# A change to a kernel

A Trainium2 kernel in Tile for eight cores. Each change is traced through the code before it is run; then its result is given, and at the end why.

## The inputs

From the reference program:

~~~python
kernel_name = 'mk_decoder_postln_d1_seqx_r4_7a6ce6'
~~~

The reference program's inputs, by name, type and shape, before any split over the cores:

~~~text
x: bfloat16 [4, 512, 256]
ctx_1024: bfloat16 [4, 512, 256]
L0_attn_Wq: bfloat16 [256, 256]
L0_attn_bq: bfloat16 [256]
L0_attn_Wk: bfloat16 [256, 256]
L0_attn_bk: bfloat16 [256]
L0_attn_Wv: bfloat16 [256, 256]
L0_attn_bv: bfloat16 [256]
L0_attn_Wo: bfloat16 [256, 256]
L0_attn_bo: bfloat16 [256]
L0_xattn_Wq: bfloat16 [256, 256]
L0_xattn_bq: bfloat16 [256]
L0_xattn_Wk: bfloat16 [256, 256]
L0_xattn_bk: bfloat16 [256]
L0_xattn_Wv: bfloat16 [256, 256]
L0_xattn_bv: bfloat16 [256]
L0_xattn_Wo: bfloat16 [256, 256]
L0_xattn_bo: bfloat16 [256]
L0_ffn_gate_w: bfloat16 [256, 8]
L0_ffn_gate_b: bfloat16 [8]
L0_ffn_w1: bfloat16 [8, 256, 1024]
L0_ffn_b1: bfloat16 [8, 1024]
L0_ffn_w2: bfloat16 [8, 1024, 256]
L0_ffn_b2: bfloat16 [8, 256]
L0_ffn_ws1: bfloat16 [256, 1024]
L0_ffn_bs1: bfloat16 [1024]
L0_ffn_ws2: bfloat16 [1024, 256]
L0_ffn_bs2: bfloat16 [256]
~~~

## The kernel

This version passes the check below. Parts that the changes do not touch are left out, as marked.

~~~python
import ml_dtypes
import numpy as np
from contextlib import ExitStack
import concourse.bass as bass
from concourse import mybir
from concourse.libnrt import PhysicalAddress, get_dma_mask_from_physical, logical_to_physical_core_id
F32 = mybir.dt.float32
BF = mybir.dt.bfloat16
U32 = mybir.dt.uint32
AF = mybir.ActivationFunctionType
ALU = mybir.AluOpType
AX = mybir.AxisListType
PE = mybir.EngineType.PE
ACT = mybir.EngineType.Activation
SP = mybir.EngineType.SP
DVE = mybir.EngineType.DVE
POOL = mybir.EngineType.Pool
NEG = -1e30
def input_shard_spec():
    return {
        "x": (("core_a", "core_b"), None, None),
        "ctx_1024": (("core_a", "core_b"), None, None),
    }
def _const_ident():
    return np.eye(128, dtype=np.float32).astype(ml_dtypes.bfloat16)
def _const_bf():
    k = np.arange(128)[:, None]
    q = np.arange(128)[None, :]
    utri = (k <= q).astype(np.float32)
    ones = np.ones((128, 128), np.float32)
    iota = np.tile(np.arange(1, 129, dtype=np.float32)[None, :], (128, 1))
    iota8 = np.tile(np.arange(8, dtype=np.float32)[None, :], (128, 1))
    even = ((np.arange(128) // 16) % 2 == 0).astype(np.float32)[:, None]
    return np.concatenate([utri, ones, iota, iota8, even, 1.0 - even], axis=1).astype(ml_dtypes.bfloat16)
def _const_mask():
    m = np.zeros((2, 128, 4, 256), np.float32)
    p = np.arange(128)
    for h in range(2):
        for t in range(2):
            qpos = ((3 - t) if h else t) * 128 + p
            for kb in range(4):
                kpos = kb * 128 + p
                m[h, :, kb, t * 128:(t + 1) * 128] = np.where(kpos[:, None] > qpos[None, :], NEG, 0.0)
    return m.reshape(2, 128, 1024).astype(ml_dtypes.bfloat16)
def kernel(tc, ins, outs):
    nc = tc.nc
    out = outs[0]
    V, S, T, G, P = nc.vector, nc.scalar, nc.tensor, nc.gpsimd, nc.sync
    id_d = nc.inline_tensor(_const_ident(), name="cident")
    cb_d = nc.inline_tensor(_const_bf(), name="cbf")
    cm_d = nc.inline_tensor(_const_mask(), name="cmask")
    with ExitStack() as es:
        sb = es.enter_context(tc.sbuf_pool(name="sb", bufs=1))
        wk = es.enter_context(tc.sbuf_pool(name="wk", bufs=2))
        order = ExitStack()
        es.enter_context(order)
        order.enter_context(tc.manual_schedule(engines={PE, ACT, SP}))
        pools = ExitStack()
        cur = {}
        def phase(name, n_big, n_sm):
            pools.close()
            cur["p"] = pools.enter_context(tc.psum_pool(name=name, bufs=1, reuse_waits="tile"))
            cur["n"] = (n_big, n_sm)
        def sm(name, dt=F32):
            return cur["p"].tile([128, 512 if dt is F32 else 1024], dt, name=name, tag="sm", bufs=cur["n"][1])
        def big(name):
            return cur["p"].tile([128, 2, 512], F32, name=name, tag="big", bufs=cur["n"][0])
        phase("psA", 0, 8)
        x = ins["x"]
        ctx = ins["ctx_1024"]
        def wview(key):
            return ins[key].rearrange("(c p) n -> p c n", p=128)
        def wtile(nm):
            return sb.tile([128, 2, 256], BF, name=nm)
        zz = sb.tile([128, 512], BF, name="zz")
        V.memset(zz[:], 0.0)
        def warm(n, w=512):
            pz = sm("pz")
            for _ in range(n):
                T.matmul(pz[:, 0:w], lhsT=zz[:, 0:128], rhs=zz[:, 0:w], start=True, stop=True, skip_group_check=True)
        warm(8)
        xs = sb.tile([128, 4, 256], BF, name="xs")
        P.dma_start(out=xs[:], in_=x[0, :, :].rearrange("(t p) n -> p t n", p=128))
        ident = sb.tile([128, 128], BF, name="ident")
        S.dma_start(out=ident[:], in_=id_d[:, :])
        wk1, wq1, wv1, wo1 = wtile("wk1"), wtile("wq1"), wtile("wv1"), wtile("wo1")
        S.dma_start(out=wk1[:], in_=wview("L0_attn_Wk"))
        S.dma_start(out=wq1[:], in_=wview("L0_attn_Wq"))
        S.preload_act_table_set("natural_log_exp_and_others")
        brow1 = sb.tile([6, 128], BF, name="brow1")
        for i, key in enumerate(("L0_attn_bk", "L0_attn_bq", "L0_attn_bv")):
            G.dma_start(out=brow1[2 * i:2 * i + 2, :], in_=ins[key].rearrange("(a b) -> a b", b=128))
        h_t = T.partition_id() % 2
        h_g = G.partition_id() % 2
        mask = sb.tile([128, 4, 256], BF, name="mask")
        G.dma_start(out=mask[:], in_=cm_d[bass.ds(h_g, 1), :, :].rearrange("a p (k n) -> (a p) k n", k=4))
        P.dma_start(out=wv1[:], in_=wview("L0_attn_Wv"))
        P.dma_start(out=wo1[:], in_=wview("L0_attn_Wo"))
        cs = sb.tile([128, 4, 256], BF, name="cs")
        P.dma_start(out=cs[:], in_=ctx[0, :, :].rearrange("(t p) n -> p t n", p=128))
        cb = sb.tile([128, 394], BF, name="cb")
        P.dma_start(out=cb[:], in_=cb_d[:, :])
        utri = cb[:, 0:128]
        ones = cb[:, 128:256]
        iota = cb[:, 256:384]
        iota8 = cb[:, 384:392]
        xw = sb.tile([128, 4, 2, 256], BF, name="xw")
        for i, key in enumerate(("L0_xattn_Wk", "L0_xattn_Wv", "L0_xattn_Wq", "L0_xattn_Wo")):
            P.dma_start(out=xw[:, i], in_=wview(key))
        brow2 = sb.tile([76, 128], BF, name="brow2")
        r = 0
        brofs = {}
        for key, n in (("L0_xattn_bk", 2), ("L0_xattn_bq", 2), ("L0_ffn_bs1", 8)):
            G.dma_start(out=brow2[r:r + n, :], in_=ins[key].rearrange("(a b) -> a b", b=128))
            brofs[key] = r
            r += n
        G.dma_start(out=brow2[r:r + 64, :], in_=ins["L0_ffn_b1"].rearrange("e (a b) -> (e a) b", b=128))
        brofs["L0_ffn_b1"] = r
        nb2 = r + 64
        xo = sb.tile([128, 2, 256], BF, name="xo")
        for t in range(2):
            G.dma_start(out=xo[:, t, :], in_=x[0, bass.ds(h_g * ((3 - 2 * t) * 128) + t * 128, 128), :])
        bo_b = sb.tile([128, 256], BF, name="bo_b")
        G.dma_start(out=bo_b[:], in_=ins["L0_attn_bo"].rearrange("(a n) -> a n", a=1).to_broadcast([128, 256]))
        orow = sb.tile([1, 3 * 256 + 8], BF, name="orow")
        for i, key in enumerate(("L0_xattn_bv", "L0_xattn_bo", "L0_ffn_bs2")):
            G.dma_start(out=orow[:, i * 256:(i + 1) * 256], in_=ins[key].rearrange("(a b) -> a b", a=1))
        G.dma_start(out=orow[:, 768:776], in_=ins["L0_ffn_gate_b"].rearrange("(a b) -> a b", a=1))
        gw = sb.tile([128, 2, 8], BF, name="gw")
        P.dma_start(out=gw[:], in_=wview("L0_ffn_gate_w"))
        b2 = sb.tile([8, 256], BF, name="b2")
        P.dma_start(out=b2[:], in_=ins["L0_ffn_b2"][:, :])
        ws1 = sb.tile([128, 2, 1024], BF, name="ws1")
        ws2 = sb.tile([128, 8, 256], BF, name="ws2")
        w1 = []
        w2 = []
        def moe_weight_loads(after):
            V.tensor_copy(out=ws1[0:1, 0, 0:1], in_=after)
            P.dma_start(out=ws1[:], in_=wview("L0_ffn_ws1"))
            P.dma_start(out=ws2[:], in_=ins["L0_ffn_ws2"].rearrange("(m p) n -> p m n", p=128))
            for e2 in range(4):
                a = sb.tile([128, 2, 2, 1024], BF, name=f"w1_{e2}")
                P.dma_start(out=a[:], in_=ins["L0_ffn_w1"][2 * e2:2 * e2 + 2].rearrange("e (c p) n -> p e c n", p=128))
                b = sb.tile([128, 2, 8, 256], BF, name=f"w2_{e2}")
                P.dma_start(out=b[:], in_=ins["L0_ffn_w2"][2 * e2:2 * e2 + 2].rearrange("e (m p) n -> p e m n", p=128))
                w1.extend([a[:, 0], a[:, 1]])
                w2.extend([b[:, 0], b[:, 1]])
        eps = sb.tile([128, 1], F32, name="eps")
        V.memset(eps[:], 1e-5)
        recv = sb.tile([128, 2, 2, 4, 256], BF, name="recv")
        V.memset(recv[:], 0.0)
        VE = sb.tile([128, 4, 257], BF, name="VE")
        V.memset(VE[:, :, 256:257], 1.0)
        V2 = sb.tile([128, 3, 16, 17], BF, name="V2")
        V.memset(V2[:, :, :, 16:17], 1.0)
        eo = sb.tile([128, 2], F32, name="eo")
        V.tensor_copy(out=eo[:], in_=cb[:, 392:394])
        xob = sb.tile([128, 2, 256], F32, name="xob")
        G.tensor_tensor(out=xob[:], in0=xo[:], in1=bo_b[:].unsqueeze(1).to_broadcast([128, 2, 256]), op=ALU.add)
        xT = sb.tile([128, 2, 512], BF, name="xT")
        for c in range(2):
            pt = sm("pt_x", BF)
            for t in range(4):
                T.transpose(pt[:, t * 128:(t + 1) * 128], xs[:, t, c * 128:(c + 1) * 128], ident[:])
            (S.copy if c else V.tensor_copy)(out=xT[:, c, :], in_=pt[:, 0:512])
        bcol1 = sb.tile([128, 6], F32, name="bcol1")
        pt = sm("pt_b1", BF)
        T.transpose(pt[:, 0:6], brow1[:, :], ident[0:6, 0:6])
        V.tensor_copy(out=bcol1[:], in_=pt[:, 0:6])
        KT = sb.tile([128, 2, 512], BF, name="KT")
        QT = sb.tile([128, 2, 256], BF, name="QT")
        VT = sb.tile([128, 2, 512], BF, name="VT")
        def proj512(w, dst, b0):
            for m in range(2):
                pk = sm("pk")
                for c in range(2):
                    T.matmul(pk[:], lhsT=w[:, c, m * 128:(m + 1) * 128], rhs=xT[:, c, :], start=c == 0, stop=c == 1)
                if m == 0:
                    V.tensor_scalar(out=dst[:, 0, :], in0=pk[:], scalar1=bcol1[:, b0:b0 + 1], scalar2=None, op0=ALU.add)
                else:
                    S.activation(out=dst[:, 1, :], in_=pk[:], func=AF.Identity, bias=bcol1[:, b0 + 1:b0 + 2])
        def blk(t):
            return h_t * ((3 - 2 * t) * 128) + t * 128
        proj512(wk1, KT, 0)
        for m in range(2):
            pq = sm("pq")
            for t in range(2):
                for c in range(2):
                    T.matmul(pq[:, t * 128:(t + 1) * 128], lhsT=wq1[:, c, m * 128:(m + 1) * 128],
                             rhs=xT[:, c, bass.ds(blk(t), 128)], start=c == 0, stop=c == 1)
            if m == 0:
                V.tensor_scalar(out=QT[:, 0, :], in0=pq[:, 0:256], scalar1=bcol1[:, 2:3], scalar2=None, op0=ALU.add)
            else:
                S.activation(out=QT[:, 1, :], in_=pq[:, 0:256], func=AF.Identity, bias=bcol1[:, 3:4])
        PT = sb.tile([128, 4, 256], BF, name="PT")
        for kb in range(4):
            if kb % 2 == 0:
                sc = sm("sc")
            o = sc[:, (kb % 2) * 256:(kb % 2) * 256 + 256]
            for m in range(2):
                T.matmul(o, lhsT=KT[:, m, kb * 128:(kb + 1) * 128], rhs=QT[:, m, :], start=m == 0, stop=False)
            T.matmul(o, lhsT=ident[:], rhs=mask[:, kb, :], start=False, stop=True)
            if kb % 2:
                S.activation(out=PT[:, kb - 1:kb + 1, :].rearrange("p k n -> p (k n)"), in_=sc[:], func=AF.Exp,
                             scale=1.0 / 16)
        cT = sb.tile([128, 2, 384], BF, name="cT")
        xwT = sb.tile([128, 4, 2, 256], BF, name="xwT")
        K2f = sb.tile([128, 2, 384], BF, name="K2f")
        K2 = [sb.tile([128, 2, 384], BF, name=f"K2_{par}") for par in range(2)]
        bcol = sb.tile([128, nb2], F32, name="bcol")
        def bc(key, i):
            o = brofs[key] + i
            return bcol[:, o:o + 1]
        def xw_transpose(i, eng):
            pt = sm("pt_w", BF)
            for ec in range(2):
                for fc in range(2):
                    o = ec * 256 + fc * 128
                    T.transpose(pt[:, o:o + 128], xw[:, i, fc, ec * 128:(ec + 1) * 128], ident[:])
            (V.tensor_copy if eng is V else S.copy)(out=xwT[:, i].rearrange("p c n -> p (c n)"), in_=pt[:, 0:512])
        proj512(wv1, VT, 4)
        for c in range(2):
            pt = sm("pt_c", BF)
            for t in range(3):
                T.transpose(pt[:, t * 128:(t + 1) * 128],
                            cs[:].rearrange("p t n -> p (t n)")[:, bass.ds(2 * blk(t) + c * 128, 128)], ident[:])
            V.tensor_copy(out=cT[:, c, :], in_=pt[:, 0:384])
        xw_transpose(0, V)
        xw_transpose(1, S)
        for t in range(4):
            if t % 2 == 0:
# ... lines 232 to 235 left out
            if t % 2:
                (S.copy if t == 3 else V.tensor_copy)(out=VE[:, t - 1:t + 1, 0:256],
                                                      in_=pv[:].rearrange("p (t n) -> p t n", t=2))
        pt = sm("pt_b", BF)
        T.transpose(pt[:, 0:nb2], brow2[:, :], ident[0:nb2, 0:nb2])
        V.tensor_copy(out=bcol[:], in_=pt[:, 0:nb2])
        for m in range(2):
            pk = sm("pk2")
            for c in range(2):
                T.matmul(pk[:, 0:384], lhsT=xwT[:, 0, c, m * 128:(m + 1) * 128], rhs=cT[:, c, :], start=c == 0, stop=c == 1)
            S.activation(out=K2f[:, m, :], in_=pk[:, 0:384], func=AF.Identity, bias=bc("L0_xattn_bk", m))
            for par in range(2):
                V.tensor_scalar(out=K2[par][:, m, :], in0=K2f[:, m, :], scalar1=eo[:, par:par + 1], scalar2=None, op0=ALU.mult)
        def ln_stats(xin, pfx):
            st = wk.tile([128, 6], F32, name="st", tag=f"st{pfx}")
            V.bn_stats(out=st[:], in_=xin)
            mv = wk.tile([128, 2], F32, name="mv", tag=f"mv{pfx}")
            V.bn_aggr(out=mv[:], in_=st[:])
            ln = wk.tile([128, 1], F32, name="ln", tag=f"ln{pfx}")
            S.activation(out=ln[:], in_=mv[:, 1:2], func=AF.Ln, bias=eps[:])
            rs = wk.tile([128, 1], F32, name="rs", tag=f"rs{pfx}")
            S.activation(out=rs[:], in_=ln[:], func=AF.Exp, scale=-0.5)
            return mv, rs
        def ln_apply(eng, o, xin, mv, rs):
            eng.tensor_scalar(out=o, in0=xin, scalar1=mv[:, 0:1], scalar2=rs[:], op0=ALU.subtract, op1=ALU.mult)
        x1f = sb.tile([128, 2, 256], F32, name="x1f")
        x1l = sb.tile([128, 2, 256], BF, name="x1l")
        x1b = sb.tile([128, 2, 256], BF, name="x1b")
        rsum = sb.tile([128, 66], F32, name="rsum")
        def self_pv(q, probs, ri, eng):
            po = sm("po")
            for k in range(4):
                T.matmul(po[:, 0:257], lhsT=probs(k), rhs=VE[:, k, :], start=k == 0, stop=k == 3)
            V.reciprocal(out=ri, in_=po[:, 256:257])
            xp = wk.tile([128, 256], F32, name="xp")
            V.scalar_tensor_tensor(out=xp[:], in0=po[:, 0:256], scalar=ri, in1=xob[:, q, :], op0=ALU.mult, op1=ALU.add)
            mv, rs = ln_stats(xp[:], "a")
            ln_apply(V, x1b[:, q, :], xp[:], mv, rs)
            ln_apply(eng, x1f[:, q, :], xp[:], mv, rs)
            eng.tensor_tensor(out=x1l[:, q, :], in0=x1f[:, q, :], in1=x1b[:, q, :], op=ALU.subtract)
        xw_transpose(2, S)
        for t in range(3):
            if t % 2 == 0:
                pv = sm("pv3")
            o = pv[:, (t % 2) * 256:(t % 2) * 256 + 256]
            for c in range(2):
                T.matmul(o, lhsT=cT[:, c, t * 128:(t + 1) * 128], rhs=xwT[:, 1, c, :], start=c == 0, stop=False)
            T.matmul(o, lhsT=ones[0:1, :], rhs=orow[:, 0:256], start=False, stop=True)
            if t == 1:
                S.copy(out=V2[:, 0:2, :, 0:16], in_=pv[:].rearrange("p (t h d) -> p t h d", d=16, t=2))
        S.copy(out=V2[:, 2, :, 0:16], in_=pv[:, 0:256].rearrange("p (h d) -> p h d", d=16))
        for q in range(2):
            self_pv(q, lambda k: PT[:, k, q * 128:(q + 1) * 128], rsum[:, 64 + q:65 + q], G)
        xw_transpose(3, V)
        moe_weight_loads(bcol[0:1, 0:1])
        def transpose256(src, name, pool=sb):
            dst = pool.tile([128, 2, 256], BF, name=name)
            for t in range(2):
                pt = sm("pt_" + name, BF)
                for c in range(2):
                    T.transpose(pt[:, c * 128:(c + 1) * 128], src[:, t, c * 128:(c + 1) * 128], ident[:])
                V.tensor_copy(out=dst[:, :, t * 128:(t + 1) * 128], in_=pt[:, 0:256].rearrange("p (c n) -> p c n", c=2))
            return dst
        Q2 = sb.tile([128, 2, 256], BF, name="Q2")
        def project_q2(x1T):
            for m in range(2):
                pq = sm("pq2")
                for c in range(2):
                    T.matmul(pq[:, 0:256], lhsT=xwT[:, 2, c, m * 128:(m + 1) * 128], rhs=x1T[:, c, :], start=c == 0, stop=c == 1)
                if m == 0:
                    V.tensor_scalar(out=Q2[:, m, :], in0=pq[:, 0:256], scalar1=bc("L0_xattn_bq", m), scalar2=None, op0=ALU.add)
                else:
                    S.activation(out=Q2[:, m, :], in_=pq[:, 0:256], func=AF.Identity, bias=bc("L0_xattn_bq", m))
        project_q2(transpose256(x1b, "x1T"))
        phase("psB", 2, 2)
        units = []
        for c in range(2):
            units += [("own", c, par, gp) for par in range(2) for gp in range(2)] + [("nbr", c, 0, gp) for gp in range(2)]
        pps = {}
        AC = {}
        def scores(u):
            kind, c, par, gp = units[u]
            s2 = big("sc2")
            if kind == "own":
                for gi in range(2):
                    g = gp * 2 + gi
                    rows = slice(32 * g, 32 * g + 32)
                    for kb in range(2):
                        T.matmul(s2[:, gi, kb * 256:(kb + 1) * 256], lhsT=K2[par][rows, c, kb * 128:(kb + 1) * 128],
                                 rhs=Q2[rows, c, :], start=True, stop=True, tile_position=(32 * g, 0))
                pp = wk.tile([128, 2, 2, 256], BF, name="pp", tag="pp", bufs=4)
                S.activation(out=pp[:].rearrange("p a b n -> p a (b n)"), in_=s2[:], func=AF.Exp, scale=0.25)
            else:
                for gi in range(2):
                    g = gp * 2 + gi
                    rows = slice(32 * g, 32 * g + 32)
                    for pa in range(2):
                        T.matmul(s2[:, gi, pa * 128:(pa + 1) * 128], lhsT=K2[pa][rows, c, 256:384],
                                 rhs=Q2[rows, c, 128:256], start=True, stop=True, tile_position=(32 * g, 0))
                pp = wk.tile([128, 2, 2, 128], BF, name="pn", tag="pn", bufs=3)
                S.activation(out=pp[:].rearrange("p a b n -> p a (b n)"), in_=s2[:, :, 0:256], func=AF.Exp, scale=0.25)
            pps[u] = pp
        def pv_unit(u):
            kind, c, par, gp = units[u]
            pp = pps[u]
            if (c, 0) not in AC:
                for q in range(2):
                    AC[c, q] = [sm("AC")[:, 0:272].rearrange("p (a h d) -> p a h d", a=2, h=8), True]
            def mm(q, a, hh, lhsT, kb, last):
                t = AC[c, q]
                T.matmul(t[0][:, a, hh, :], lhsT=lhsT, rhs=V2[:, kb, c * 8 + hh, :], start=t[1], stop=last, skip_group_check=True)
                t[1] = False
            if kind == "own":
                for q in range(2):
                    for gi in range(2):
                        hh = (gp * 2 + gi) * 2 + par
                        for kb in range(2):
                            w = pp[:, gi, kb, q * 128:(q + 1) * 128]
                            if kb == q:
                                mm(q, 0, hh, w, kb, True)
                            mm(q, 1, hh, w, kb, kb == 1 and q == 0)
            else:
                for gi in range(2):
                    for pa in range(2):
                        mm(1, 1, (gp * 2 + gi) * 2 + pa, pp[:, gi, pa, :], 2, True)
        tO = sb.tile([128, 2, 2, 2, 128], BF, name="tO")
        def combine(c, q):
            t = AC[c, q][0]
            i = 16 * (2 * c + q)
            rr = rsum[:, i:i + 16].rearrange("p (a h) -> p a h", a=2)
            V.reciprocal(out=rr, in_=t[:, :, :, 16])
            V.tensor_tensor(out=tO[:, q, c].rearrange("p a (h d) -> p a h d", d=16), in0=t[:, :, :, 0:16],
                            in1=rr.unsqueeze(3).to_broadcast([128, 2, 8, 16]), op=ALU.mult)
        OT = sb.tile([128, 2, 2, 128], BF, name="OT")
        po2 = []
        def out_transpose(c, q, eng):
            pt = big("pt_o")[:, 0, :]
            for a in range(2):
                T.matmul(pt[:, 0:128], lhsT=tO[:, q, c, a, :], rhs=ident[:], start=a == 0, stop=a == 1)
            (S.copy if eng is S else V.tensor_copy)(out=OT[:, q, c, :], in_=pt[:, 0:128])
        def out_start():
            for q in range(2):
                po2.append(cur["p"].tile([128, 256], F32, name="po2", tag=f"po2_{q}", bufs=1))
                T.matmul(po2[q][:], lhsT=ident[:], rhs=x1b[:, q, :], start=True, stop=False)
                T.matmul(po2[q][:], lhsT=ident[:], rhs=x1l[:, q, :], start=False, stop=False)
                T.matmul(po2[q][:], lhsT=ones[0:1, :], rhs=orow[:, 256:512], start=False, stop=False)
        def out_proj(c, q):
            T.matmul(po2[q][:], lhsT=OT[:, q, c, :], rhs=xwT[:, 3, c, :], start=False, stop=c == 1)
        for u in range(2):
            scores(u)
        for u in range(len(units)):
            kind, c, par, gp = units[u]
            if u + 2 < len(units):
                scores(u + 2)
            pv_unit(u)
            if kind == "own" and (par, gp) == (1, 1):
                combine(c, 0)
            if kind == "nbr" and gp == 1:
                combine(c, 1)
            if u == 7:
                out_start()
        x2f = sb.tile([128, 2, 256], F32, name="x2f")
        x2l = sb.tile([128, 2, 256], BF, name="x2l")
        x2b = sb.tile([128, 2, 256], BF, name="x2b")
        for q in range(2):
            out_transpose(0, q, S)
        for q in range(2):
            out_proj(0, q)
        for q in range(2):
            out_transpose(1, q, S)
            out_proj(1, q)
        sts = []
        for q in range(2):
            mv, rs = ln_stats(po2[q][:], "b")
            ln_apply(V, x2b[:, q, :], po2[q][:], mv, rs)
            sts.append((mv, rs))
        S.preload_act_table_set("gelu_and_others")
        phase("psC", 0, 6)
        def gate(x2T_, pool, eng):
            pg = sm("pg")
            for t in range(2):
                o = pg[:, t * 8:(t + 1) * 8]
                for c in range(2):
                    T.matmul(o, lhsT=x2T_[:, c, t * 128:(t + 1) * 128], rhs=gw[:, c, :], start=c == 0, stop=False)
                T.matmul(o, lhsT=ones[0:1, :], rhs=orow[:, 768:776], start=False, stop=True)
            lg = pool.tile([128, 2, 8], F32, name="lg")
            V.tensor_copy(out=lg[:].rearrange("p t e -> p (t e)"), in_=pg[:, 0:16])
            mx = pool.tile([128, 2, 8], F32, name="mx")
            ix = pool.tile([128, 2, 8], U32, name="ix")
            for t in range(2):
                V.max(out=mx[:, t, :], in_=lg[:, t, :])
                V.max_index(out=ix[:, t, :], in_max=mx[:, t, :], in_values=lg[:, t, :])
            ixf = pool.tile([128, 2, 2], F32, name="ixf")
            V.tensor_copy(out=ixf[:], in_=ix[:, :, 0:2])
            oh = pool.tile([128, 2, 2, 8], F32, name="oh")
            for t in range(2):
                V.tensor_tensor(out=oh[:, t], in0=iota8.unsqueeze(1).to_broadcast([128, 2, 8]),
                                in1=ixf[:, t, :].unsqueeze(2).to_broadcast([128, 2, 8]), op=ALU.is_equal)
            Mb = pool.tile([128, 2, 8], BF, name="Mb")
            V.tensor_tensor(out=Mb[:], in0=oh[:, :, 0, :], in1=oh[:, :, 1, :], op=ALU.add)
            df = pool.tile([128, 2], F32, name="df")
            eng.tensor_tensor(out=df[:], in0=mx[:, :, 0], in1=mx[:, :, 1], op=ALU.subtract)
            th = pool.tile([128, 2], F32, name="th")
            S.activation(out=th[:], in_=df[:], func=AF.Tanh, scale=0.5)
            wt = pool.tile([128, 2, 2], F32, name="wt")
            eng.tensor_scalar(out=wt[:, :, 0], in0=th[:], scalar1=0.5, scalar2=0.5, op0=ALU.mult, op1=ALU.add)
            eng.tensor_scalar(out=wt[:, :, 1], in0=th[:], scalar1=-0.5, scalar2=0.5, op0=ALU.mult, op1=ALU.add)
            ohw = pool.tile([128, 2, 2, 8], F32, name="ohw")
            for t in range(2):
                eng.tensor_tensor(out=ohw[:, t], in0=oh[:, t], in1=wt[:, t, :].unsqueeze(2).to_broadcast([128, 2, 8]), op=ALU.mult)
            Cf = pool.tile([128, 2, 8], F32, name="Cf")
            eng.tensor_tensor(out=Cf[:], in0=ohw[:, :, 0, :], in1=ohw[:, :, 1, :], op=ALU.add)
            Cb = pool.tile([128, 2, 8], BF, name="Cb")
            eng.tensor_copy(out=Cb[:], in_=Cf[:])
            return Mb, Cf, Cb
        x2T = transpose256(x2b, "x2T")
        Mb, Cf, Cb = gate(x2T, sb, G)
        for q in range(2):
            ln_apply(V, x2f[:, q, :], po2[q][:], *sts[q])
            G.tensor_tensor(out=x2l[:, q, :], in0=x2f[:, q, :], in1=x2b[:, q, :], op=ALU.subtract)
        yac = cur["p"].tile([128, 512], F32, name="yac")
        ptb = cur["p"].tile([128, 512], F32, name="ptb")
        yacc = [yac[:, t * 256:(t + 1) * 256] for t in range(2)]
        hs = sb.tile([128, 8, 256], BF, name="hs")
        def shared1(half):
            for bk in range(2):
                ph = sm("phs")
                for mi in range(2):
                    m = 4 * half + 2 * bk + mi
                    for c in range(2):
                        T.matmul(ph[:, mi * 256:(mi + 1) * 256], lhsT=ws1[:, c, m * 128:(m + 1) * 128], rhs=x2T[:, c, :],
                                 start=c == 0, stop=c == 1)
                for mi in range(2):
                    m = 4 * half + 2 * bk + mi
                    S.activation(out=hs[:, m, :], in_=ph[:, mi * 256:(mi + 1) * 256], func=AF.Gelu,
                                 bias=bc("L0_ffn_bs1", m))
        shared1(0)
        shared1(1)
        pp_ = sm("ppos")
        T.matmul(pp_[:, 0:16], lhsT=utri, rhs=Mb[:].rearrange("p t e -> p (t e)"), start=True, stop=False)
        T.matmul(pp_[:, 8:16], lhsT=ones, rhs=Mb[:, 0, :], start=False, stop=True)
        rcl = sb.tile([128, 66], F32, name="rcl")
        G.tensor_scalar(out=rcl[:], in0=rsum[:], scalar1=1e-30, scalar2=1e20, op0=ALU.max, op1=ALU.min)
        rbad = sb.tile([128, 66], BF, name="rbad")
        V.tensor_tensor(out=rbad[:], in0=rcl[:], in1=rsum[:], op=ALU.not_equal)
        T.matmul(pp_[0:1, 32:98], lhsT=ones[:, 0:1], rhs=rbad[:], start=True, stop=True)
        for t in range(2):
            T.matmul(pp_[0:1, 128:136], lhsT=ones[:, 0:1], rhs=Mb[:, t, :], start=t == 0, stop=t == 1)
        vpos = sb.tile([128, 16], F32, name="vpos")
        V.tensor_tensor(out=vpos[:], in0=pp_[:, 0:16], in1=Mb[:].rearrange("p t e -> p (t e)"), op=ALU.mult)
        Pe = sb.tile([128, 8, 2, 128], BF, name="Pe")
        PeW = sb.tile([128, 8, 2, 128], BF, name="PeW")
        for e in range(8):
            for t in range(2):
                V.tensor_scalar(out=Pe[:, e, t, :], in0=iota, scalar1=vpos[:, t * 8 + e:t * 8 + e + 1], scalar2=None,
                                op0=ALU.is_equal)
                G.tensor_scalar(out=PeW[:, e, t, :], in0=iota, scalar1=vpos[:, t * 8 + e:t * 8 + e + 1],
                                scalar2=Cf[:, t, e:e + 1], op0=ALU.is_equal, op1=ALU.mult)
        flf = sb.tile([1, 16], F32, name="flf")
        V.memset(flf[:], 0.0)
        V.tensor_reduce(out=flf[:, 1:2], in_=pp_[0:1, 32:98], op=ALU.add, axis=AX.X)
        V.tensor_copy(out=flf[:, 2:10], in_=pp_[0:1, 128:136])
        V.tensor_reduce(out=flf[:, 0:1], in_=pp_[0:1, 128:136], op=ALU.max, axis=AX.X)
        V.tensor_scalar(out=flf[:, 0:1], in0=flf[:, 0:1], scalar1=128.0, scalar2=0.0, op0=ALU.subtract, op1=ALU.max)
        V.tensor_tensor(out=flf[:, 0:1], in0=flf[:, 0:1], in1=flf[:, 1:2], op=ALU.add)
        fl = sb.tile([1, 16], mybir.dt.int32, name="fl")
        V.tensor_copy(out=fl[:], in_=flf[:])
# ... lines 503 to 509 left out
        CT = sb.tile([8, 2, 128], BF, name="CT")
# ... lines 511 to 513 left out
        def dispatch(e, Pe=hot):
            pgx = sm("pgx")
            for c in range(2):
                for t in range(2):
                    T.matmul(pgx[:, c * 128:(c + 1) * 128], lhsT=x2b[:, t, c * 128:(c + 1) * 128], rhs=Pe[e, t],
                             start=t == 0, stop=t == 1)
            XT[e] = wk.tile([128, 2, 128], BF, name="XT", tag="XT", bufs=2)
            V.tensor_copy(out=XT[e][:].rearrange("p c n -> p (c n)"), in_=pgx[:, 0:256])
        def slots_t(e, PeW=hotw):
            o = ptb[:, (e % 2) * 256:(e % 2) * 256 + 256]
            for t in range(2):
                T.matmul(o[:, t * 128:(t + 1) * 128], lhsT=PeW[e, t], rhs=ident[:], start=True, stop=True)
            PTe[e] = wk.tile([128, 256], BF, name="PTe", tag="PTe", bufs=3)
            V.tensor_copy(out=PTe[e][:], in_=o)
        def first(e):
            hT[e] = wk.tile([128, 8, 128], BF, name="hT", tag="hT", bufs=2)
# ... lines 530 to 540 left out
        def second(e):
            py = sm("py")
            for m in range(8):
                T.matmul(py[:, 0:256], lhsT=hT[e][:, m, :], rhs=w2[e][:, m, :], start=m == 0, stop=m == 7)
            Y[e] = wk.tile([128, 256], BF, name="Y", tag="Y", bufs=2)
            V.tensor_copy(out=Y[e][:], in_=py[:, 0:256])
        def scatter(e):
            for t in range(2):
                T.matmul(yacc[t], lhsT=PTe[e][:, t * 128:(t + 1) * 128], rhs=Y[e][:], start=False, stop=e == 7,
                         skip_group_check=True)
# ... lines 551 to 574 left out
        def more_slots(e):
            vp2 = slow.tile([128, 2], F32, name="vp2")
# ... lines 577 to 579 left out
            pe2 = slow.tile([128, 1, 2, 128], BF, name="pe2")
            pw2 = slow.tile([128, 1, 2, 128], BF, name="pw2")
# ... lines 582 to 590 left out
        def safe_path():
            for q in range(2):
# ... lines 593 to 598 left out
                mxs = slow.tile([128, 1], F32, name="mxs")
                V.tensor_reduce(out=mxs[:], in_=s[:], op=ALU.max, axis=AX.X)
                nms = slow.tile([128, 1], F32, name="nms")
                V.tensor_scalar(out=nms[:], in0=mxs[:], scalar1=-1.0 / 16, scalar2=None, op0=ALU.mult)
                p = slow.tile([128, 512], BF, name="p_self")
# ... lines 604 to 607 left out
                pT = slow.tile([128, 4, 128], BF, name="pT_self")
                V.tensor_copy(out=pT[:].rearrange("p k n -> p (k n)"), in_=pt[:, 0:512])
                ri = slow.tile([128, 1], F32, name="ri_self")
                self_pv(q, lambda k: pT[:, k, :], ri[:], V)
            project_q2(transpose256(x1b, "x1T_s", slow))
            Os = slow.tile([128, 2, 256], BF, name="Os")
            for q in range(2):
                nk = 2 + q
                for hd in range(16):
# ... lines 617 to 623 left out
                    mx2 = slow.tile([128, 2], F32, name="mx2")
                    nm2 = slow.tile([128, 2], F32, name="nm2")
                    l2 = slow.tile([128, 2], F32, name="l2")
                    pr = [slow.tile([128, 128], F32, name="p_own"), slow.tile([128, 384], F32, name="p_win")]
# ... lines 628 to 638 left out
                    w = slow.tile([128, 384], BF, name="w_x")
# ... lines 640 to 643 left out
                    wT = slow.tile([128, 384], BF, name="wT_x")
# ... lines 645 to 651 left out
            acc = slow.tile([128, 2, 256], F32, name="acc")
# ... lines 653 to 664 left out
            hsl = slow.tile([128, 8, 256], BF, name="hsl")
            CTs = slow.tile([8, 2, 128], BF, name="CTs")
# ... lines 667 to 692 left out
        mine = [sb.tile([128, 256], BF, name=f"mine{t}") for t in range(2)]
        def final_norm():
            st = [wk.tile([128, 6], F32, name="st", tag="stc") for t in range(2)]
            mv = [wk.tile([128, 2], F32, name="mv", tag="mvc") for t in range(2)]
            ln = [wk.tile([128, 1], F32, name="ln", tag="lnc") for t in range(2)]
            rs = [wk.tile([128, 1], F32, name="rs", tag="rsc") for t in range(2)]
# ... lines 699 to 707 left out
        order.enter_context(tc.manual_schedule(engines={PE, ACT, SP, DVE}))
# ... lines 709 to 726 left out
                def phys(r):
                    return logical_to_physical_core_id(arm.logical - rank + r, arm.node_id_4, trn_type="TRN2")
# ... lines 729 to 744 left out
~~~

## The check

Each version is built for the chip and then run in the instruction-level simulator with its race detector on. The run must end, and the outputs must be finite and agree with the reference within bounds. A version can fail by a data race, a semaphore race, a deadlock, NaN or inf, wrong values, a read of memory that it has not written, or a refusal by the build. The simulator fills memory that was never written with NaN and refuses most reads of bytes that still belong to an earlier tile. Tile gives a tile its slot at its first write; tiles of one tag take their slots in the order in which the code first writes them, while other ready work may be reordered; a deadlock over slots is found when the kernel is built.

## Change 1, to the kernel above

~~~diff
--- before.py
+++ after.py
@@ -74,8 +74,8 @@
             return sb.tile([128, 2, 256], BF, name=nm)
         zz = sb.tile([128, 512], BF, name="zz")
         V.memset(zz[:], 0.0)
-        def warm(n, w=512):
-            pz = sm("pz")
+        def warm(n, w=512, tile=None):
+            pz = sm("pz") if tile is None else tile
             for _ in range(n):
                 T.matmul(pz[:, 0:w], lhsT=zz[:, 0:128], rhs=zz[:, 0:w], start=True, stop=True, skip_group_check=True)
         warm(8)
@@ -84,22 +84,25 @@
         ident = sb.tile([128, 128], BF, name="ident")
         S.dma_start(out=ident[:], in_=id_d[:, :])
         wk1, wq1, wv1, wo1 = wtile("wk1"), wtile("wq1"), wtile("wv1"), wtile("wo1")
+        S.dma_start(out=wq1[:], in_=wview("L0_attn_Wq"))
         S.dma_start(out=wk1[:], in_=wview("L0_attn_Wk"))
-        S.dma_start(out=wq1[:], in_=wview("L0_attn_Wq"))
         S.preload_act_table_set("natural_log_exp_and_others")
         brow1 = sb.tile([6, 128], BF, name="brow1")
-        for i, key in enumerate(("L0_attn_bk", "L0_attn_bq", "L0_attn_bv")):
-            G.dma_start(out=brow1[2 * i:2 * i + 2, :], in_=ins[key].rearrange("(a b) -> a b", b=128))
+        def brow_load(i):
+            key = ("L0_attn_bk", "L0_attn_bq", "L0_attn_bv")[i]
+            P.dma_start(out=brow1[2 * i:2 * i + 2, :], in_=ins[key].rearrange("(a b) -> a b", b=128))
+        brow_load(1)
+        brow_load(0)
         h_t = T.partition_id() % 2
         h_g = G.partition_id() % 2
         mask = sb.tile([128, 4, 256], BF, name="mask")
         G.dma_start(out=mask[:], in_=cm_d[bass.ds(h_g, 1), :, :].rearrange("a p (k n) -> (a p) k n", k=4))
         P.dma_start(out=wv1[:], in_=wview("L0_attn_Wv"))
+        brow_load(2)
         P.dma_start(out=wo1[:], in_=wview("L0_attn_Wo"))
         cs = sb.tile([128, 4, 256], BF, name="cs")
         P.dma_start(out=cs[:], in_=ctx[0, :, :].rearrange("(t p) n -> p t n", p=128))
         cb = sb.tile([128, 394], BF, name="cb")
-        P.dma_start(out=cb[:], in_=cb_d[:, :])
         utri = cb[:, 0:128]
         ones = cb[:, 128:256]
         iota = cb[:, 256:384]
@@ -107,6 +110,8 @@
         xw = sb.tile([128, 4, 2, 256], BF, name="xw")
         for i, key in enumerate(("L0_xattn_Wk", "L0_xattn_Wv", "L0_xattn_Wq", "L0_xattn_Wo")):
             P.dma_start(out=xw[:, i], in_=wview(key))
+            if i == 1:
+                P.dma_start(out=cb[:], in_=cb_d[:, :])
         brow2 = sb.tile([76, 128], BF, name="brow2")
         r = 0
         brofs = {}
@@ -181,7 +186,6 @@
                     S.activation(out=dst[:, 1, :], in_=pk[:], func=AF.Identity, bias=bcol1[:, b0 + 1:b0 + 2])
         def blk(t):
             return h_t * ((3 - 2 * t) * 128) + t * 128
-        proj512(wk1, KT, 0)
         for m in range(2):
             pq = sm("pq")
             for t in range(2):
@@ -192,6 +196,7 @@
                 V.tensor_scalar(out=QT[:, 0, :], in0=pq[:, 0:256], scalar1=bcol1[:, 2:3], scalar2=None, op0=ALU.add)
             else:
                 S.activation(out=QT[:, 1, :], in_=pq[:, 0:256], func=AF.Identity, bias=bcol1[:, 3:4])
+        proj512(wk1, KT, 0)
         PT = sb.tile([128, 4, 256], BF, name="PT")
         for kb in range(4):
             if kb % 2 == 0:
@@ -236,26 +241,21 @@
             if t % 2:
                 (S.copy if t == 3 else V.tensor_copy)(out=VE[:, t - 1:t + 1, 0:256],
                                                       in_=pv[:].rearrange("p (t n) -> p t n", t=2))
-        pt = sm("pt_b", BF)
-        T.transpose(pt[:, 0:nb2], brow2[:, :], ident[0:nb2, 0:nb2])
-        V.tensor_copy(out=bcol[:], in_=pt[:, 0:nb2])
-        for m in range(2):
-            pk = sm("pk2")
-            for c in range(2):
-                T.matmul(pk[:, 0:384], lhsT=xwT[:, 0, c, m * 128:(m + 1) * 128], rhs=cT[:, c, :], start=c == 0, stop=c == 1)
-            S.activation(out=K2f[:, m, :], in_=pk[:, 0:384], func=AF.Identity, bias=bc("L0_xattn_bk", m))
-            for par in range(2):
-                V.tensor_scalar(out=K2[par][:, m, :], in0=K2f[:, m, :], scalar1=eo[:, par:par + 1], scalar2=None, op0=ALU.mult)
-        def ln_stats(xin, pfx):
+        def ln_moments(xin, pfx):
             st = wk.tile([128, 6], F32, name="st", tag=f"st{pfx}")
             V.bn_stats(out=st[:], in_=xin)
             mv = wk.tile([128, 2], F32, name="mv", tag=f"mv{pfx}")
             V.bn_aggr(out=mv[:], in_=st[:])
+            return mv
+        def ln_rstd(mv, pfx):
             ln = wk.tile([128, 1], F32, name="ln", tag=f"ln{pfx}")
             S.activation(out=ln[:], in_=mv[:, 1:2], func=AF.Ln, bias=eps[:])
             rs = wk.tile([128, 1], F32, name="rs", tag=f"rs{pfx}")
             S.activation(out=rs[:], in_=ln[:], func=AF.Exp, scale=-0.5)
-            return mv, rs
+            return rs
+        def ln_stats(xin, pfx):
+            mv = ln_moments(xin, pfx)
+            return mv, ln_rstd(mv, pfx)
         def ln_apply(eng, o, xin, mv, rs):
             eng.tensor_scalar(out=o, in0=xin, scalar1=mv[:, 0:1], scalar2=rs[:], op0=ALU.subtract, op1=ALU.mult)
         x1f = sb.tile([128, 2, 256], F32, name="x1f")
@@ -273,7 +273,24 @@
             ln_apply(V, x1b[:, q, :], xp[:], mv, rs)
             ln_apply(eng, x1f[:, q, :], xp[:], mv, rs)
             eng.tensor_tensor(out=x1l[:, q, :], in0=x1f[:, q, :], in1=x1b[:, q, :], op=ALU.subtract)
+        pt = sm("pt_b", BF)
+        T.transpose(pt[:, 0:nb2], brow2[:, :], ident[0:nb2, 0:nb2])
+        V.tensor_copy(out=bcol[:], in_=pt[:, 0:nb2])
+        def k2_proj(m, eng):
+            pk = sm("pk2")
+            for c in range(2):
+                T.matmul(pk[:, 0:384], lhsT=xwT[:, 0, c, m * 128:(m + 1) * 128], rhs=cT[:, c, :], start=c == 0, stop=c == 1)
+            S.activation(out=K2f[:, m, :], in_=pk[:, 0:384], func=AF.Identity, bias=bc("L0_xattn_bk", m))
+            for par in range(2):
+                eng.tensor_scalar(out=K2[par][:, m, :], in0=K2f[:, m, :], scalar1=eo[:, par:par + 1], scalar2=None,
+                                  op0=ALU.mult)
+        k2_proj(0, V)
+        for q in range(2):
+            self_pv(q, lambda k: PT[:, k, q * 128:(q + 1) * 128], rsum[:, 64 + q:65 + q], G)
+        moe_weight_loads(bcol[0:1, 0:1])
         xw_transpose(2, S)
+        k2_proj(1, G)
+        xw_transpose(3, S)
         for t in range(3):
             if t % 2 == 0:
                 pv = sm("pv3")
@@ -284,17 +301,15 @@
             if t == 1:
                 S.copy(out=V2[:, 0:2, :, 0:16], in_=pv[:].rearrange("p (t h d) -> p t h d", d=16, t=2))
         S.copy(out=V2[:, 2, :, 0:16], in_=pv[:, 0:256].rearrange("p (h d) -> p h d", d=16))
-        for q in range(2):
-            self_pv(q, lambda k: PT[:, k, q * 128:(q + 1) * 128], rsum[:, 64 + q:65 + q], G)
-        xw_transpose(3, V)
-        moe_weight_loads(bcol[0:1, 0:1])
-        def transpose256(src, name, pool=sb):
+        def transpose256(src, name, pool=sb, fill=None):
             dst = pool.tile([128, 2, 256], BF, name=name)
             for t in range(2):
                 pt = sm("pt_" + name, BF)
                 for c in range(2):
                     T.transpose(pt[:, c * 128:(c + 1) * 128], src[:, t, c * 128:(c + 1) * 128], ident[:])
                 V.tensor_copy(out=dst[:, :, t * 128:(t + 1) * 128], in_=pt[:, 0:256].rearrange("p (c n) -> p c n", c=2))
+                if fill is not None:
+                    warm(1, 256, fill)
             return dst
         Q2 = sb.tile([128, 2, 256], BF, name="Q2")
         def project_q2(x1T):
@@ -302,15 +317,13 @@
                 pq = sm("pq2")
                 for c in range(2):
                     T.matmul(pq[:, 0:256], lhsT=xwT[:, 2, c, m * 128:(m + 1) * 128], rhs=x1T[:, c, :], start=c == 0, stop=c == 1)
-                if m == 0:
-                    V.tensor_scalar(out=Q2[:, m, :], in0=pq[:, 0:256], scalar1=bc("L0_xattn_bq", m), scalar2=None, op0=ALU.add)
-                else:
-                    S.activation(out=Q2[:, m, :], in_=pq[:, 0:256], func=AF.Identity, bias=bc("L0_xattn_bq", m))
+                V.tensor_scalar(out=Q2[:, m, :], in0=pq[:, 0:256], scalar1=bc("L0_xattn_bq", m), scalar2=None, op0=ALU.add)
         project_q2(transpose256(x1b, "x1T"))
         phase("psB", 2, 2)
         units = []
         for c in range(2):
-            units += [("own", c, par, gp) for par in range(2) for gp in range(2)] + [("nbr", c, 0, gp) for gp in range(2)]
+            for par in range(2):
+                units += [("own", c, par, gp) for gp in range(2)] + [("nbr", c, 0, par)]
         pps = {}
         AC = {}
         def scores(u):
@@ -367,20 +380,24 @@
             V.tensor_tensor(out=tO[:, q, c].rearrange("p a (h d) -> p a h d", d=16), in0=t[:, :, :, 0:16],
                             in1=rr.unsqueeze(3).to_broadcast([128, 2, 8, 16]), op=ALU.mult)
         OT = sb.tile([128, 2, 2, 128], BF, name="OT")
-        po2 = []
+        po2 = [cur["p"].tile([128, 512], F32, name="po2", tag=f"po2_{q}", bufs=1) for q in range(2)]
         def out_transpose(c, q, eng):
-            pt = big("pt_o")[:, 0, :]
+            o = po2[q][:, 256 + c * 128:256 + (c + 1) * 128]
             for a in range(2):
-                T.matmul(pt[:, 0:128], lhsT=tO[:, q, c, a, :], rhs=ident[:], start=a == 0, stop=a == 1)
-            (S.copy if eng is S else V.tensor_copy)(out=OT[:, q, c, :], in_=pt[:, 0:128])
-        def out_start():
-            for q in range(2):
-                po2.append(cur["p"].tile([128, 256], F32, name="po2", tag=f"po2_{q}", bufs=1))
-                T.matmul(po2[q][:], lhsT=ident[:], rhs=x1b[:, q, :], start=True, stop=False)
-                T.matmul(po2[q][:], lhsT=ident[:], rhs=x1l[:, q, :], start=False, stop=False)
-                T.matmul(po2[q][:], lhsT=ones[0:1, :], rhs=orow[:, 256:512], start=False, stop=False)
+                T.matmul(o, lhsT=tO[:, q, c, a, :], rhs=ident[:], start=False, stop=a == 1, skip_group_check=True)
+            (S.copy if eng is S else V.tensor_copy)(out=OT[:, q, c, :], in_=o)
+        def out_mm(q, lhsT, rhs, start=False, stop=False):
+            T.matmul(po2[q][:, 0:256], lhsT=lhsT, rhs=rhs, start=start, stop=stop, skip_group_check=True)
         def out_proj(c, q):
-            T.matmul(po2[q][:], lhsT=OT[:, q, c, :], rhs=xwT[:, 3, c, :], start=False, stop=c == 1)
+            out_mm(q, OT[:, q, c, :], xwT[:, 3, c, :], stop=c == 1)
+        extra = {}
+        for q in range(2):
+            extra[2 + 3 * q] = lambda q=q: out_mm(q, ident[:], x1b[:, q, :], start=True)
+            extra[3 + 3 * q] = lambda q=q: out_mm(q, ident[:], x1l[:, q, :])
+            extra[4 + 3 * q] = lambda q=q: out_mm(q, ones[0:1, :], orow[:, 256:512])
+        extra[8] = lambda: [out_transpose(0, q, V) for q in range(2)]
+        extra[9] = lambda: out_proj(0, 0)
+        extra[10] = lambda: out_proj(0, 1)
         for u in range(2):
             scores(u)
         for u in range(len(units)):
@@ -392,25 +409,29 @@
                 combine(c, 0)
             if kind == "nbr" and gp == 1:
                 combine(c, 1)
-            if u == 7:
-                out_start()
+            if u in extra:
+                extra[u]()
         x2f = sb.tile([128, 2, 256], F32, name="x2f")
         x2l = sb.tile([128, 2, 256], BF, name="x2l")
         x2b = sb.tile([128, 2, 256], BF, name="x2b")
-        for q in range(2):
-            out_transpose(0, q, S)
-        for q in range(2):
-            out_proj(0, q)
+        order.close()
+        order.enter_context(tc.manual_schedule(engines={PE, ACT, SP, DVE}))
         for q in range(2):
             out_transpose(1, q, S)
+        for q in range(2):
             out_proj(1, q)
-        sts = []
+        pz2 = big("pz2")[:, 0, :]
+        warm(3, 512, pz2)
+        sts = [ln_moments(po2[q][:, 0:256], "b") for q in range(2)]
+        sts = [(mv, ln_rstd(mv, "b")) for mv in sts]
         for q in range(2):
-            mv, rs = ln_stats(po2[q][:], "b")
-            ln_apply(V, x2b[:, q, :], po2[q][:], mv, rs)
-            sts.append((mv, rs))
+            ln_apply(V, x2b[:, q, :], po2[q][:, 0:256], *sts[q])
+        nmr = sb.tile([128, 2], F32, name="nmr")
+        for q in range(2):
+            G.tensor_scalar(out=nmr[:, q:q + 1], in0=sts[q][0][:, 0:1], scalar1=sts[q][1][:], scalar2=-1.0, op0=ALU.mult,
+                            op1=ALU.mult)
+            S.activation(out=x2f[:, q, :], in_=po2[q][:, 0:256], func=AF.Identity, scale=sts[q][1][:], bias=nmr[:, q:q + 1])
         S.preload_act_table_set("gelu_and_others")
-        phase("psC", 0, 6)
         def gate(x2T_, pool, eng):
             pg = sm("pg")
             for t in range(2):
@@ -448,11 +469,13 @@
             Cb = pool.tile([128, 2, 8], BF, name="Cb")
             eng.tensor_copy(out=Cb[:], in_=Cf[:])
             return Mb, Cf, Cb
-        x2T = transpose256(x2b, "x2T")
+        x2T = transpose256(x2b, "x2T", fill=pz2)
         Mb, Cf, Cb = gate(x2T, sb, G)
+        phase("psC", 0, 6)
         for q in range(2):
-            ln_apply(V, x2f[:, q, :], po2[q][:], *sts[q])
             G.tensor_tensor(out=x2l[:, q, :], in0=x2f[:, q, :], in1=x2b[:, q, :], op=ALU.subtract)
+        order.close()
+        order.enter_context(tc.manual_schedule(engines={PE, ACT, SP}))
         yac = cur["p"].tile([128, 512], F32, name="yac")
         ptb = cur["p"].tile([128, 512], F32, name="ptb")
         yacc = [yac[:, t * 256:(t + 1) * 256] for t in range(2)]
~~~

### Trace

1. The hunks in diff order.
 - `warm` takes an optional `tile`.
 - The DMAs of `wq1` and `wk1` swap on the ACT queue. `brow1` loads move from G to P, in order 1, 0, then 2 after `wv1`. The `cb` load moves behind `xw[:, 1]`.
 - `proj512(wk1, KT, 0)` moves behind the `QT` loop.
 - `ln_stats` splits into `ln_moments` and `ln_rstd`. The `bcol` block and the K2 projection (now `k2_proj`) move. `self_pv`, `moe_weight_loads` and `xw_transpose(3)` move.
 - `transpose256` gains `fill`. `project_q2` uses V for both m.
 - `units` are reordered. `po2` tiles become `[128, 512]` with transposes in columns 256:512. `extra` spreads matmuls over the loop.
 - The tail gets a DVE manual schedule, `pz2`, `nmr`, and `x2f` on ACT. `phase("psC", 0, 6)` moves behind `gate`.

2. Loads. `brow_load(i)` writes rows 2i and 2i+1 with the key of the same index, so bk stays at 0:2, bq at 2:4, bv at 4:6. `bcol1[:, 2:3]` for Q and `proj512(wk1, KT, 0)` still match. Does the move off G lose a cast, which the Trainium skill allows only on the GpSimd queue? `P.dma_start(out=b2[:], in_=ins["L0_ffn_b2"][:, :])` already loads a bias into BF from P, and `xo` by G and `xs` by P read the same `x`. The G queue was therefore not there for a cast.

3. Late `cb`. Its first readers are `eo`, the later `ones` matmuls and `iota`. All are recorded after the DMA in the code, and `utri`, `ones` and `iota` are only views. SP runs in order, and no DMA ahead of `cb` on P waits for a reader of `cb`.

4. SP order and `moe_weight_loads(bcol[0:1, 0:1])`. The `V.tensor_copy` into `ws1` needs `bcol`, written by the `pt_b` block above it. That needs `brow2` (G), `ident` (ACT queue) and the PE stream ahead of it, which needs `xs`, `wv1`, `wo1`, `cs`, `xw`. All of these are earlier on P, so there is no cycle.

5. Definitions. `k2_proj` uses `bc`, `K2f`, `K2`, `eo`, `xwT[:, 0]` and `cT`, all written earlier. `k2_proj(1, G)` has operands `K2f`, `K2`, `eo`, all SBUF; GpSimd touches no PSUM. `xwT[:, 2]` is written by `xw_transpose(2, S)` before `project_q2`, and `xwT[:, 3]` before `out_proj`. `self_pv` needs `VE`, `PT` and `xob`, all earlier.

6. Slots in psA: 8 `sm` banks. ACT order is now K2f m=0, Ln/Exp for q=0 and q=1, the copy of weight 2, K2f m=1, the copy of weight 3, then V2. The Ln of q waits on V, which waits on `po`, earlier on PE. Each slot's release depends only on readers recorded before the next writer, so program order satisfies every wait.

7. Units by hand for c=0: 0 own(par0,gp0), 1 own(par0,gp1), 2 nbr gp0, 3 own(par1,gp0), 4 own(par1,gp1), 5 nbr gp1. For c=1 they are 6 to 11. `combine(c, 0)` runs at 4 and 10, `combine(c, 1)` at 5 and 11. q=0 takes only own units, complete at 4; q=1 is complete at 5.

8. Does nbr before own par1 break accumulation? At u=2, `mm(1, 1, hh, ...)` writes hh 0..3 of `AC[0,1]`. Its `t[1]` became False in unit 0, whose first q=1 matmul cleared the bank. hh 1 and 3 have clear bits and are overwritten; unit 3's own matmuls then add with start False. hh 0 and 2 already hold unit 0's values and are added to. The sums are the same in another order. The last write to hh 1 and 3 now has stop False, but `skip_group_check=True` is given, and the Trainium skill says the last flag has no observable effect.

9. AC slots: 2 `sm` banks. At u=6 `AC[1,0]` and `AC[1,1]` need `AC[0,*]` released. Both combines were recorded at u=4 and 5, and V is not blocked by anything later. Lookahead: at u=0, `scores(2)` needs the first `big` slot, freed by ACT's exp of unit 0. Live `pp` tiles number at most 3 of 4, `pn` at most 2 of 3.

10. psB banks: 2 × 2 for big, 2 for sm, 1 + 1 for po2 give 8. A `[128, 512]` F32 tile is 2048 bytes, exactly one bank.

11. Shared bank in `po2`. `extra` keys: 2, 3, 4 for q=0, then 5, 6, 7 for q=1, lambdas binding `q=q`; then 8, 9, 10. Key 2 (5 for q=1) has `start=True` on columns 0:256 and, per the Trainium skill, clears bits over the whole 2 KiB bank. Could it wipe a transpose? Transposes first come at u=8, after 5, and PE is in program order. At u=8 columns 256:384 have clear bits: a=0 overwrites, a=1 adds. The sum over a is what the earlier code formed. `out_transpose(1, q, S)` finds 384:512 equally clear. No later start touches these banks, and columns 0:256 keep their bits, so `out_proj` adds.

12. Readiness: at u=8 `tO[:, q, 0]` exists (combines at 4 and 5); `tO[:, q, 1]` exists after u=11. `out_proj(0, q)` at 9 and 10 reads `OT` copied by V at 8. For two engines on one bank, the copy of `OT` reads `po2[q]` while PE may next write `po2[q]`; the tracker serializes pairs in one bank of one tensor, and `out_proj` needs `OT` anyway.

13. Tail. `pz2` takes a `big` slot after the last `sc2` tiles are exponentiated; nothing reads it. Its last write is the fill in `transpose256`, ahead of `phase("psC", 0, 6)`. Tags `stb`, `mvb`, `lnb`, `rsb` each hold two tiles with bufs=2, and no third comes before `ln_apply`. DVE order: moments 0 and 1, `x2b` 0 and 1, copies of `x2T`, gate. ACT: both `OT` copies, Ln/Exp pairs, then `x2f` after `nmr` on G, which reads only `mv` and `rs` in SBUF. No wait points forward.

14. `x2f`: scale `rs` and bias `-mean*rs` give `(x - mean)*rs`, matching the old result up to fp32 rounding. ACT accepts a per-partition scale and bias. `nmr` uses a pointer scalar1 and an immediate scalar2 on SBUF operands. The `x2l` difference on G follows both writers.

15. Gate in psB: `pt_x2T` twice, then `pg`, on 2 sm slots; `pg` waits for V's first copy, recorded earlier. psC then has 6 + 1 + 1 = 8 banks. All `po2` readers now precede the close, which the earlier text did not manage.

16. `order.close()` empties the stack and re-enters; after the tail one context with {PE, ACT, SP} is open, as before. safe_path is partly left out; its printed calls `self_pv`, `project_q2` and `transpose256` keep their signatures. `nmr` adds only a few bytes of SBUF.

17. Weighing: no printed line yields a fault. The riskiest new access is the start-less transpose in columns 256:512 of `po2[q]`. It is closed by `extra[2 + 3 * q]` with `start=True` on the same bank at u=2 and u=5, ahead of u=8 on an ordered PE. What remains open is unseen use of the old names in safe_path. The forecast is a pass.

Verdict before the run: it passes the check (chance of passing: 86 in 100).

### Result

The version passed the check.

## Why change 1 passed

A near version deadlocked:

~~~text
concourse.bass_interp.DeadlockException: Deadlock detected!
Core 0, ins I-672, BassTilePoolBoundary (release boundary of pool psB) from kernel.py::61 deadlocked waiting for instruction I-725, InstTensorScalarPtr from kernel.py::260 to complete in instruction I-672
Core 0, ins I-672, BassTilePoolBoundary (release boundary of pool psB) from kernel.py::61 deadlocked waiting for instruction I-727, InstTensorScalarPtr from kernel.py::260 to complete in instruction I-672
Core 0, ins I-672, BassTilePoolBoundary (release boundary of pool psB) from kernel.py::61 deadlocked waiting for instruction I-4698, BassTileRelease from test.py::541 to start in instruction I-672
[cut]
~~~

From that version to this one (the hunks that bear on the fault; 3 others are left out):

~~~diff
--- before.py
+++ after.py
@@ -421,11 +421,16 @@
         for q in range(2):
             out_proj(1, q)
-        warm(3)
+        pz2 = big("pz2")[:, 0, :]
+        warm(3, 512, pz2)
         sts = [ln_moments(po2[q][:, 0:256], "b") for q in range(2)]
         sts = [(mv, ln_rstd(mv, "b")) for mv in sts]
         for q in range(2):
             ln_apply(V, x2b[:, q, :], po2[q][:, 0:256], *sts[q])
+        nmr = sb.tile([128, 2], F32, name="nmr")
+        for q in range(2):
+            G.tensor_scalar(out=nmr[:, q:q + 1], in0=sts[q][0][:, 0:1], scalar1=sts[q][1][:], scalar2=-1.0, op0=ALU.mult,
+                            op1=ALU.mult)
+            S.activation(out=x2f[:, q, :], in_=po2[q][:, 0:256], func=AF.Identity, scale=sts[q][1][:], bias=nmr[:, q:q + 1])
         S.preload_act_table_set("gelu_and_others")
-        phase("psC", 0, 6)
         def gate(x2T_, pool, eng):
             pg = sm("pg")
@@ -465,8 +470,8 @@
             eng.tensor_copy(out=Cb[:], in_=Cf[:])
             return Mb, Cf, Cb
-        x2T = transpose256(x2b, "x2T", fill=1)
+        x2T = transpose256(x2b, "x2T", fill=pz2)
         Mb, Cf, Cb = gate(x2T, sb, G)
+        phase("psC", 0, 6)
         for q in range(2):
-            ln_apply(V, x2f[:, q, :], po2[q][:, 0:256], *sts[q])
             G.tensor_tensor(out=x2l[:, q, :], in0=x2f[:, q, :], in1=x2b[:, q, :], op=ALU.subtract)
         order.close()
~~~

The place most easily broken is the boundary between psB and psC while DVE is held in code order. The message gives the rule: releasing psB waits for the recorded tile readers to complete, even ones written later in the code.

In the near version `phase("psC", 0, 6)` stood before `gate`, and `ln_apply(V, x2f[:, q, :], po2[q][:, 0:256], *sts[q])` after it. Under `manual_schedule(engines={PE, ACT, SP, DVE})` those two V instructions queue behind the `x2T` copies and the gate's reads, which need psC tiles. The psC tiles need psB released, and I-672 waits for I-725 and I-727, both `InstTensorScalarPtr`. These are likely the two `x2f` normalizations, one per q; the message does not name the tensor. I-4698 is likely the release of a tile behind them.

In the kernel before the change the late `x2f` reads stood behind the boundary too, but DVE was not in the schedule, so Tile could move them ahead.

This version computes `x2f` with `S.activation` before the gate, keeps transposes, `pg` and `pz2` in psB, and puts `phase("psC", 0, 6)` after `gate`. Every `po2` read then precedes the boundary.

On a chip. No chip run of this version is shown, and a pass in the simulator leaves that open.

The trace in hindsight. The forecast was right. Steps 13 and 15 decided it: the listed DVE order, and "All `po2` readers now precede the close". Recounts agree: combines at u=4, 5, 10 and 11; psB 4+2+2=8 banks; psC 6+1+1=8. Step 9's bounds of 3 and 2 are loose: any three consecutive units hold two own and one nbr. Step 17 ranked the start-less transpose riskiest, while the near run broke at the boundary that step 15 closed. Step 4 rested on left-out lines for `wo1`, step 16 for the slow path. The pass settles the build order and the printed path's values; whether the slow path ran is not shown.

To carry over. When an engine is put under a manual schedule around a PSUM pool change, check that each of its reads of the old pool's tiles comes, in code order, before its first instruction that needs the new pool.
